# A change to a kernel

A Trainium2 kernel in Tile. Each change is traced through the code before it is run; then its result is given, and at the end why.

## The inputs

From the reference program:

~~~python
kernel_name = 'mk_prb_d1_jaxref_r4_1b7da6'
~~~

The reference program's inputs, by name, type and shape:

~~~text
L0_attn_hidden_states: float32 [1, 2048, 1024]
L0_attn_in_proj_w: float32 [10304, 1024]
L0_attn_conv_weight: float32 [6144, 4]
L0_attn_conv_bias: float32 [6144]
L0_attn_dt_bias: float32 [64]
L0_attn_A_log: float32 [64]
L0_attn_D: float32 [64]
L0_attn_norm_weight: float32 [4096]
L0_attn_out_proj_w: float32 [1024, 4096]
L0_ffn_W_base: float32 [1024, 1024]
L0_ffn_b_base: float32 [1024]
L0_ffn_W_router: float32 [8, 1024]
L0_ffn_A: float32 [8, 16, 1024]
L0_ffn_B: float32 [8, 1024, 16]
~~~

## The kernel

This version passes the check below. Parts that the changes do not touch are left out, as marked.

~~~python
from contextlib import ExitStack
import concourse.bass as bass
import concourse.tile as tile
from concourse import mybir
from concourse.masks import make_identity
from concourse._compat import with_exitstack
F32 = mybir.dt.float32
AF = mybir.ActivationFunctionType
ALU = mybir.AluOpType
AX = mybir.AxisListType
L = 2048
DM = 1024
H = 64
HP = 64
G = 8
HG = H // G
INNER = H * HP
NCT = 48
KW = 4
NE = 8
RANK = 16
SCALING = 2.0
EPS = 1e-5
P = 128
TS = 1024
NS = L // TS
TB = 512
Q = 128
NQ = TB // Q
KT = DM // P
KH = KT // 2
NW = 12
PRE = 5
POST = 2
NSM = H + NE + NE * RANK
@with_exitstack
def mamba_lora_kernel(
    ctx: ExitStack,
# ... lines 39 to 48 left out
    w_out: bass.AP,
    w_base: bass.AP,
    b_base: bass.AP,
    lora_b: bass.AP,
    outT: bass.AP,
):
# ... lines 55 to 69 stand in the diff
        tc.keep_in_program_order(nc.tensor.transpose(out, in_, ident))
    ones = const.tile([P, P], F32, name="ones")
    nc.vector.memset(ones, 1.0)
    ident = const.tile([P, P], F32, name="ident")
    make_identity(nc, ident)
    eps = const.tile([P, 1], F32, name="eps")
    nc.vector.memset(eps, EPS)
    x_view = xT.rearrange("(k p) l -> p k l", p=P)
    piece_of = {}
    def load_piece(s, i, tag, pool):
        t = pool.tile([P, KT, 2, Q], F32, tag=tag, name=f"piece_{s}_{i}")
        if s == 0:
            for h in range(2):
                nc.sync.dma_start(
                    t[:, 4 * h : 4 * h + 4].rearrange("p k n q -> p k (n q)"),
                    x_view[:, 4 * h : 4 * h + 4, i * 2 * Q : (i + 1) * 2 * Q],
                )
        else:
            for n in range(2):
                at = s * TS + n * TB + i * Q
                nc.sync.dma_start(t[:, :, n, :], x_view[:, :, at : at + Q])
        piece_of[s, i] = t
    load_piece(0, 0, "rawx", p1)
    load_piece(0, 1, "sg", p1)
    first_w = {}
    for m in range(2):
        for k in range(2):
            what = f"a{m + 1}{k + 1}"
            first_w[what] = wp.tile([P, KH, P], F32, tag="w", name=f"{what}_x0_0")
# ... lines 99 to 109 stand in the diff
    cb = p1.tile([P, NCT], F32, name="cb")
    nc.sync.dma_start(cb, conv_b)
    dsk = p1.tile([P, INNER // P], F32, name="dsk")
    nc.sync.dma_start(dsk, d_skip)
    nw = p1.tile([P, INNER // P], F32, name="nw")
    nc.sync.dma_start(nw, norm_w)
    bb = const.tile([P, KT], F32, name="bb")
    nc.sync.dma_start(bb, b_base)
    ops_of = {}
# ... lines 119 to 130 stand in the diff
            part, part,
            by.unsqueeze(1).to_broadcast([P, part.shape[1], 2 * Q]), alu,
        )
    def pairs_sum(parts):
        a, b = parts[0], parts[2]
        nc.vector.tensor_tensor(a, a, parts[1], ALU.add)
        nc.vector.tensor_tensor(b, b, parts[3], ALU.add)
        nc.vector.tensor_tensor(a, a, b, ALU.add)
        return [a[:, 0, :], a[:, 1, :]]
    def halved(flat, name, pool, tag):
        a, b = (pool.tile([P, 2, 2 * Q], F32, tag=tag, name=f"half_{name}_{j}") for j in range(2))
        nc.vector.tensor_tensor(a, flat[:, 0:2, :], flat[:, 2:4, :], ALU.add)
        nc.vector.tensor_tensor(b, flat[:, 4:6, :], flat[:, 6:8, :], ALU.add)
        nc.vector.tensor_tensor(a, a, b, ALU.add)
        return [a[:, 0, :], a[:, 1, :]]
    def over_channels(of, bank, name):
        ps = ps_one.tile([P, 2 * Q], F32, tag=bank, name=f"ps_{name}")
        for k, part in enumerate(of):
# ... lines 149 to 151 left out
    def ln_first(i):
        flat = piece_of[0, i].rearrange("p k n q -> p k (n q)")
        bank = ("aux", "y", "e", "st")[i]
# ... lines 155 to 159 left out
        ps = over_channels(of, bank, f"mean_0_{i}")
        mean = p2.tile([P, 2 * Q], F32, tag="state", name=f"mean_0_{i}")
        nc.scalar.activation(mean, ps, AF.Copy, scale=1.0 / DM)
# ... lines 163 to 166 left out
                sq = ev.tile([P, 2, 2 * Q], F32, tag="ev", name=f"lsq_0_{i}_{k}")
# ... lines 168 to 174 left out
        ps = over_channels(of, bank, f"var_0_{i}")
        cols = slice((i % 2) * 2 * Q, (i % 2 + 1) * 2 * Q)
        if i % 2 == 0:
            rstd_of[i // 2] = p2.tile([P, TB], F32, tag="xdt", name=f"rstd_{i // 2}")
        std = rstd_of[i // 2][:, cols]
        nc.scalar.activation(std, ps, AF.Sqrt, bias=eps, scale=1.0 / DM)
        nc.vector.reciprocal(std, std)
        yield
        for h, j in enumerate((0, 1) if i < 2 else (6, 2)):
            (nc.gpsimd if i < 2 else nc.vector).tensor_tensor(
                ops_of["x", 0][j][:, :, cols], flat[:, 4 * h : 4 * h + 4, :],
                std.unsqueeze(1).to_broadcast([P, 4, 2 * Q]), ALU.mult,
            )
        yield
    def first_sums():
        b11, b21, b22, t4, t1, t2, b12 = ops_of["x", 0]
        nc.vector.tensor_tensor(t1, b12, b11, ALU.subtract)
        nc.vector.tensor_tensor(t2, b22, t1, ALU.subtract)
        nc.vector.tensor_tensor(t4, b21, t2, ALU.subtract)
        nc.vector.tensor_tensor(b12, b22, b12, ALU.subtract)
    def ln_next(s, i):
        t = piece_of[s, i]
        flat = t.rearrange("p k n q -> p k (n q)")
# ... lines 198 to 204 stand in the diff
        for h in range(2):
            normal(flat[:, 4 * h : 4 * h + 4, :], mean, ALU.subtract)
            for k in (4 * h, 4 * h + 2):
                sq = ev.tile([P, 2, 2 * Q], F32, tag="ev", name=f"lsq_{s}_{i}_{k}")
                nc.scalar.activation(sq, flat[:, k : k + 2, :], AF.Square)
                sqs.append(sq)
            nc.vector.tensor_tensor(sqs[2 * h], sqs[2 * h], sqs[2 * h + 1], ALU.add)
            if h:
# ... lines 213 to 219 stand in the diff
        for h in range(2):
            normal(flat[:, 4 * h : 4 * h + 4, :], std, ALU.mult)
            yield
        b11, b12 = t[:, 0:KH, 0, :], t[:, 0:KH, 1, :]
        b21, b22 = t[:, KH:KT, 0, :], t[:, KH:KT, 1, :]
        cols = slice(i * Q, (i + 1) * Q)
        t4, t1, t2, t3 = (
            ev.tile([P, KH, Q], F32, tag="ev", name=f"t_{s}_{i}_{j}") for j in range(4)
        )
        nc.vector.tensor_tensor(t1, b12, b11, ALU.subtract)
        nc.vector.tensor_tensor(t2, b22, t1, ALU.subtract)
        yield
# ... lines 232 to 238 stand in the diff
    def small_mm(ps, x_of):
        for k in range(KT):
            mm(ps, x_of(k), wsm[:, k, :], start=(k == 0), stop=(k == KT - 1))
    def small(s, i, chunks, sm, home):
        if s not in dt_of:
            dt_of[s] = p2.tile([P, 2 * NQ, H], F32, tag="dt", name=f"dt_{s}")
            tot_of[s] = p2.tile([P, 2 * NQ, H], F32, tag="tot", name=f"tot_{s}")
        nch = sm.shape[1]
        n = f"{s}_{i}"
        def tile(what, shape):
            pool, tag = home[what]
            return pool.tile(shape, F32, tag=tag, name=f"{what}_{n}")
        dt, u, u2, po = (tile(w, [P, nch, H]) for w in ("dtp", "u", "u2", "po"))
        nc.vector.tensor_tensor(
            dt, sm[:, :, 0:H], dtb.unsqueeze(1).to_broadcast([P, nch, H]), ALU.add
# ... lines 254 to 267 left out
        at, ex = tile("at", [P, nch, H]), tile("ex", [P, nch, H])
# ... lines 269 to 271 left out
        ps = ps_one.tile([P, nch, H], F32, tag="st", name=f"ps_tot_{n}")
# ... lines 273 to 277 left out
        da, run = tile("da", [H, nch, Q]), tile("run", [H, nch, Q])
        for c0 in range(0, nch, NQ):
            m = min(NQ, nch - c0)
            ps = ps_one.tile([H, m, Q], F32, tag=("e", "aux")[c0 // NQ], name=f"ps_da_{n}_{c0}")
            for c in range(m):
                transpose(ps[:, c, :], ex[:, c0 + c, :])
            nc.scalar.copy(da[:, c0 : c0 + m, :], ps)
        yield
        for c in range(nch):
            nc.vector.tensor_tensor_scan(
                run[:, c, :], da[:, c, :], zero, 1.0, ALU.mult, ALU.add
            )
        nc.vector.memset(da[:, :, 0:1], 0.0)
        da_d = dram.tile([nch, H, Q], F32, tag=f"da_d_{n}", name=f"da_d_{n}")
        nc.sync.dma_start(da_d.rearrange("c h t -> h c t"), da)
        run_d = dram.tile([nch, H, Q], F32, tag=f"run_d_{n}", name=f"run_d_{n}")
        nc.sync.dma_start(run_d.rearrange("c h t -> h c t"), run)
        for c, of in enumerate(range(2 * NQ)[chunks]):
            decay_d[s, of] = da_d[c], run_d[c]
        yield
# ... lines 298 to 314 stand in the diff
        nc.scalar.activation(m2, m2, AF.Exp)
        nc.vector.tensor_scalar(m1, m2, 1.0, None, ALU.add)
        nc.vector.reciprocal(m1, m1)
        nc.vector.tensor_scalar(m1, m1, SCALING, None, ALU.mult)
        nc.vector.tensor_tensor(m2, m2, m1, ALU.mult)
        nc.vector.tensor_tensor(oh1, oh1, m1.to_broadcast([P, nch, NE]), ALU.mult)
        nc.vector.tensor_tensor(oh2, oh2, m2.to_broadcast([P, nch, NE]), ALU.mult)
        nc.vector.tensor_tensor(oh1, oh1, oh2, ALU.add)
        for c in range(nch):
            hv = sm[:, c, H + NE :].rearrange("p (e r) -> p e r", r=RANK)
            nc.vector.tensor_tensor(
                hv, hv, oh1[:, c, :].unsqueeze(2).to_broadcast([P, NE, RANK]), ALU.mult
            )
        yield
        hw = tile("hw", [P, nch, Q])
        for c0 in range(0, nch, NQ):
            m = min(NQ, nch - c0)
# ... lines 332 to 335 left out
        to = hw_d[:, s * TS : (s + 1) * TS].rearrange("p (c t) -> p c t", t=Q)
        nc.sync.dma_start(to[:, chunks, :], hw)
        yield
    kept = {}
    def left_operands(key, quarters, fresh, t=None):
# ... lines 341 to 348 left out
        def add(what, x, y, alu):
            t[what] = wp.tile([P, KH, P], F32, tag="w", name=f"{what}_{key}")
            nc.gpsimd.tensor_tensor(t[what], t[x], t[y], alu)
            d = dram.tile([P, KH, P], F32, tag=f"{what}_{key}", name=f"{what}_{key}_d")
            nc.sync.dma_start(d, t[what])
            kept[key, what] = d
        load("a11", q11)
        if fresh:
            load("a21", q21)
            load("a22", q22)
            add("s1", "a21", "a22", ALU.add)
            add("s2", "s1", "a11", ALU.subtract)
            load("a12", q12)
            add("s3", "a11", "a21", ALU.subtract)
            add("s4", "a12", "s2", ALU.subtract)
        else:
            load("s2", kept[key, "s2"])
            load("s1", kept[key, "s1"])
            load("a12", q12)
            load("s3", kept[key, "s3"])
# ... lines 369 to 379 stand in the diff
            ps_proj.tile([P, TB], F32, tag="proj", name=f"ps_{t}_{name}") for t in "axy"
        )
        def product(ps, i, first):
            for k in range(KH):
                mm(
                    ps, ws[i - 1][:, k, :], ops[i - 1][:, k, :],
                    start=(first and k == 0), stop=(k == KH - 1), skip_group_check=True,
                )
        def tmp(t):
            return sums.tile([P, TB], F32, tag=f"sum_{t}", name=f"{t}_{name}")
        product(pa, 1, True)
        s1 = tmp("s1")
        nc.scalar.copy(s1, pa)
        yield
        product(px, 6, True)
        s16 = tmp("s16")
        nc.vector.tensor_tensor(s16, px, s1, ALU.add)
        yield
        product(py, 5, True)
        s15 = tmp("s15")
        nc.vector.tensor_tensor(s15, py, s1, ALU.add)
        yield
        product(pa, 2, False)
        quarter(0, 0, pa, None)
        yield
        product(px, 7, False)
        quarter(1, 1, px, s15)
        yield
        product(py, 3, False)
        quarter(0, 1, py, s16)
        yield
        product(px, 4, False)
        quarter(1, 0, px, s1)
        yield
    def plain_pair(key, name, quarters, quarter):
        t = left_operands(key, quarters, True, first_w)
        yield
        for n in range(2):
            for m in range(2):
                ps = ps_proj.tile([P, 2, 2 * Q], F32, tag="proj", name=f"ps_p_{name}")
                for i in range(2):
                    x = piece_of[0, 2 * n + i].rearrange("p k n q -> p k (n q)")
                    for k in range(KT):
                        w = t[f"a{m + 1}{k // KH + 1}"]
                        mm(
                            ps[:, i, :], w[:, k % KH, :], x[:, k, :],
                            start=(i + k == 0), stop=(k == KT - 1), skip_group_check=True,
                        )
                quarter(m, n, ps.rearrange("p a t -> p (a t)"), rstd_of[n], ALU.mult)
                yield
    def stored(to, first_tile, s, func):
        def quarter(m, n, ps, add, alu=ALU.add):
            e = ev.tile([P, TB], F32, tag="ev", name="ev")
            if add is None:
                nc.scalar.activation(e, ps, func)
            else:
                nc.vector.tensor_tensor(e, ps, add, alu)
                if func != AF.Copy:
                    nc.scalar.activation(e, e, func)
            at = s * TS + n * TB
            nc.sync.dma_start(to[:, first_tile + m, at : at + TB], e)
        return quarter
    raw_d = [dram.tile([P, 6, L], F32, tag=f"raw_{g}", name=f"raw_{g}") for g in range(G)]
# ... lines 443 to 454 stand in the diff
            next(p)
            if prev is not None:
                yield from prev
            prev = p
        yield from prev
    def in_pairs():
        for s in range(NS):
            ops = lambda s=s: ops_of["x", s]
            for g in range(G):
                if s and g == 0:
                    load_ops(s)
                for q, (i0, i1) in enumerate(((0, 1), (2, 3), (4, 5))):
                    tis = [4 * g + i if i < 4 else 32 + 8 * (i - 4) + g for i in (i0, i1)]
                    key, name = f"x{g}_{q}", f"x_{s}_{g}_{q}"
                    quarters = halves(*(w_in[32 + t] for t in tis))
                    to = stored(raw_d[g], i0, s, AF.Copy)
                    if s + g + q:
                        yield pair(key, name, quarters, ops, to, s == 0)
                    else:
                        yield plain_pair(key, name, quarters, to)
                for q in range(2):
                    t = 4 * g + 2 * q
                    yield pair(
# ... lines 478 to 510 stand in the diff
        nonlocal done
        left = list(side)
        for i in range(n):
            next(stream)
            done += 1
            take = -(-len(left) // (n - i))
            for step in left[:take]:
                step()
            left = left[take:]
        for step in left:
            step()
    def steps(gen, n):
        return [lambda: next(gen, None) for _ in range(n)]
    xbc_of = {}
    raw_of = {}
    def load_raw(s, g, half):
# ... lines 527 to 529 left out
        at = s * TS + half * TB
# ... lines 531 to 535 left out
        else:
            src = raw_d[g][:, :, at - KW + 1 : at + TB]
# ... lines 538 to 540 left out
    def conv(s, g, half):
# ... lines 542 to 548 left out
        ):
# ... lines 550 to 554 left out
            for i, ti in enumerate(tis):
# ... lines 556 to 560 left out
                if i % 2:
                    two = dst[:, i - 1 : i + 1, :]
# ... lines 563 to 583 left out
    def scan_a(s, g, half, c):
        key = s, g, half, c
# ... lines 586 to 596 left out
        psm = ps_one.tile([P, 2, Q], F32, tag="aux", name=f"ps_cb_{n}")
# ... lines 598 to 608 left out
        pst = ps_one.tile([P, 4, Q], F32, tag="aux", name=f"ps_xt_{n}")
# ... lines 610 to 613 left out
        for h in range(HG):
            at = g * HG + h
# ... lines 616 to 627 left out
    def scan_b(s, g, half, c):
# ... lines 629 to 633 left out
        begins, ends = half == 0 and c == 0, half == 1 and c == NQ - 1
        first = s == 0 and begins
        last = s == NS - 1 and ends
# ... lines 637 to 663 left out
        pss = ps_one.tile([P, HG * HP], F32, tag="st", name=f"ps_st_{n}")
# ... lines 665 to 675 left out
        if ends:
            kept["state", g] = dram.tile([P, HG * HP], F32, tag=f"st_{g}", name=f"st_{g}")
            nc.sync.dma_start(kept["state", g], sv)
    sg_of = {}
    def load_gate(s, g, half):
        sg = p1.tile([P, 4, TB], F32, tag="sg", name=f"sg_{s}_{g}_{half}")
        at = s * TS + half * TB
# ... lines 683 to 698 left out
    def norm_mean(s, g, half):
        y = y_of[s, g, half]
        ps = ps_one.tile([P, TB], F32, tag="aux", name=f"ps_nv_{s}_{g}_{half}")
        mm(ps, ones, y[:, 0, :], start=True, stop=True)
        std = p1.tile([P, TB], F32, tag="rms", name=f"rms_{s}_{g}_{half}")
        nc.scalar.activation(std, ps, AF.Sqrt, bias=eps, scale=1.0 / (4 * P))
        norm_of[s, g, half] = std
    def norm_gate(s, g, half):
        xg, std = xbc_of[s, g, half][0], norm_of[s, g, half]
        nc.vector.reciprocal(std, std)
        yield
        for j in range(4):
            nc.vector.scalar_tensor_tensor(
                xg[:, j, :], xg[:, j, :], nw[:, 4 * g + j : 4 * g + j + 1], std,
                ALU.mult, ALU.mult,
            )
        yield
        at = s * TS + half * TB
        for j in (0, 2):
            two = xg[:, j : j + 2, :]
# ... lines 719 to 730 stand in the diff
    nc.vector.tensor_scalar(na, na, -1.0, None, ALU.mult)
    lns = [ln_first(i) for i in range(NQ)]
    sm0 = p1.tile([P, 2 * NQ, NSM], F32, tag="y", name="sm_0")
    def small_first(i):
        for c in range(2 * i, 2 * i + 2):
            ps = ps_one.tile(
                [P, NSM], F32, tag=("y", "e", "st", "aux")[c % 4], name=f"ps_sm_0_{c}"
            )
            lo, hi = (0, 1) if i < 2 else (6, 2)
            cols = slice((c % NQ) * Q, (c % NQ + 1) * Q)
            small_mm(ps, lambda k: ops_of["x", 0][hi if k >= KH else lo][:, k % KH, cols])
            nc.scalar.copy(sm0[:, c, :], ps)
    for i in (0, 0, 1, 1, 0, 1, 2):
        next(lns[i])
    next(stream)
    next(lns[2])
# ... lines 747 to 762 left out
    home = {
        "dtp": (p2, "xdt"), "u": (p2, "ecp"), "u2": (p2, "ecp"), "po": (p2, "xdt"),
        "at": (p2, "ecp"), "ex": (p1, "xdd"), "da": (p1, "es"), "run": (p2, "dab"),
        "hw": (p2, "bc"),
    }
    later = small(0, 0, slice(0, 2 * NQ), sm0, home)
    next(later)
    blank = [lambda: None]
    one = lambda: next(later, None)
    products(14, blank * 7 + [one, one, one] + blank * 2 + [one] + blank)
    blocks = [(s, g, h) for s in range(NS) for g in range(G) for h in range(2)]
    load_raw(*blocks[0])
    load_decays(*blocks[0], 0)
    products(14, steps(conv(*blocks[0]), 7))
    load_decays(*blocks[0], 1)
    for _ in scan_a(*blocks[0], 0):
        pass
    done = 7 * PRE
# ... lines 781 to 797 stand in the diff
        prev = blocks[b - 1] if b else None
        nxt = blocks[b + 1] if b + 1 < len(blocks) else None
        i, stage = divmod(b - 2, 3)
# ... lines 801 to 806 stand in the diff
            follow = (*blk, c + 1) if c + 1 < NQ else (*nxt, 0) if nxt else None
            second = (*blk, c + 2) if c + 2 < NQ else (*nxt, c + 2 - NQ) if nxt else None
            side = []
            if c == 0 and nxt:
                side += [lambda: load_raw(*nxt)]
            if after == 0 and c == 1:
                load_piece(*piece, "sg", p1)
                ln = ln_next(*piece)
            if after == 0 and c == 2:
                side += steps(ln, 2)
            if after == 0 and c == 3:
                side += steps(ln, 4)
            if after == 1 and c in (0, 2, 3):
                side += steps(rest, 1)
            if c in (1, 2) and nxt:
                if c == 1:
                    conv_steps = conv(*nxt)
# ... lines 824 to 829 stand in the diff
            if c == 0 and prev:
                norm_mean(*prev)
            scan_b(*blk, c)
            if second:
                load_decays(*second)
            next(a, None)
            if c == 0 and prev:
                out = norm_gate(*prev)
                parts[1:4] = [[*p, lambda: next(out, None)] for p in parts[1:4]]
                parts[3] += [lambda: next(out, None)] * 2
            if c == NQ - 1:
                sq = norm_squares(*blk)
                parts[1] += steps(sq, 2)
                parts[2] += steps(sq, 1)
            products(1, parts[1])
            next(a, None)
            products(1, parts[2])
            products(1, parts[3])
            next(a, None)
            if after == 0 and c == 1:
                next(ln)
            for i in range(4, n):
                products(1, parts[i])
            if after == 0 and c == 2:
                next(ln)
# ... lines 855 to 861 stand in the diff
                nc.scalar.copy(sm, ps)
                rest = small(*piece, slice(piece[1], 2 * NQ, NQ), sm, home)
                load_gate(*blk)
            if (after, c) in ((1, 1), (2, 0)):
                next(rest)
# ... lines 867 to 952 stand in the diff
    from concourse.bass_utils import run_bass_kernel_spmd
    v = {k.split("_", 2)[2] if k.startswith("L0_attn_") else k[3:]: np.asarray(a) for k, a in inputs.items()}
    def out_major(w):
        o, i = w.shape
        return w.reshape(o // P, P, i // P, P).transpose(0, 3, 2, 1)
    w_in = v["in_proj_w"]
    n_big = INNER + NCT * P
    small = np.concatenate(
        [w_in[n_big:], v["ffn_W_router"], v["ffn_A"].reshape(NE * RANK, DM)], axis=0
    )
    arrays = {
        "xT": v["hidden_states"][0].T,
        "w_in": out_major(w_in[:n_big]),
        "w_small": small.reshape(NSM, KT, P).transpose(2, 1, 0),
        "conv_w": v["conv_weight"].reshape(NCT, P, KW).transpose(1, 0, 2),
        "conv_b": v["conv_bias"].reshape(NCT, P).T,
        "dt_bias": v["dt_bias"].reshape(1, H),
# ... lines 970 to 976 stand in the diff
    }
    arrays = {f"in_{k}_dram": np.ascontiguousarray(a) for k, a in arrays.items()}
    nc = bacc.Bacc("TRN2", target_bir_lowering=False, num_devices=1)
    args = [
        nc.dram_tensor(k, a.shape, mybir.dt.from_np(a.dtype), kind="ExternalInput").ap()
        for k, a in arrays.items()
    ]
    args.append(nc.dram_tensor("out_0_dram", (DM, L), F32, kind="ExternalOutput").ap())
    with tile.TileContext(nc) as tc:
        mamba_lora_kernel(tc, *args)
    r = run_bass_kernel_spmd(nc, [arrays], core_ids=[0])
    return np.ascontiguousarray(np.asarray(r.results[0]["out_0_dram"]).T)[None]
~~~

## The check

Each version is built for the chip and then run in the instruction-level simulator with its race detector on. The run must end, and the outputs must be finite and agree with the reference within bounds. A version can fail by a data race, a semaphore race, a deadlock, NaN or inf, wrong values, a read of memory that it has not written, or a refusal by the build. The simulator fills memory that was never written with NaN and refuses most reads of bytes that still belong to an earlier tile. Tile gives a tile its slot at its first write; tiles of one tag take their slots in the order in which the code first writes them, while other ready work may be reordered; a deadlock over slots is found when the kernel is built.

## Change 1, to the kernel above

~~~diff
--- before.py
+++ after.py
@@ -55,15 +55,18 @@
     nc = tc.nc
     dram = ctx.enter_context(tc.tile_pool(name="dram", bufs=1, space=bass.MemoryType.DRAM))
     const = ctx.enter_context(tc.tile_pool(name="const", bufs=1))
-    op = ctx.enter_context(tc.tile_pool(name="op", bufs=1))
-    wp = ctx.enter_context(tc.tile_pool(name="wp", bufs=NW))
-    ev = ctx.enter_context(tc.tile_pool(name="ev", bufs=4))
-    sums = ctx.enter_context(tc.tile_pool(name="sums", bufs=1))
+    in_ctx = ExitStack()
+    op = in_ctx.enter_context(tc.tile_pool(name="op", bufs=1, side="right"))
+    wp = in_ctx.enter_context(tc.tile_pool(name="wp", bufs=NW, side="right"))
+    ev = in_ctx.enter_context(tc.tile_pool(name="ev", bufs=4, side="right"))
+    sums = in_ctx.enter_context(tc.tile_pool(name="sums", bufs=1, side="right"))
     ps_proj = ctx.enter_context(tc.tile_pool(name="ps_proj", bufs=4, space=bass.MemoryType.PSUM))
     ps_one = ctx.enter_context(tc.tile_pool(name="ps_one", bufs=1, space=bass.MemoryType.PSUM))
     scan_ctx = ExitStack()
     p1 = scan_ctx.enter_context(tc.tile_pool(name="p1", bufs=1))
     p2 = scan_ctx.enter_context(tc.tile_pool(name="p2", bufs=2))
+    ln_ctx = ExitStack()
+    lp = ln_ctx.enter_context(tc.tile_pool(name="lp", bufs=1))
     def mm(*args, **kw):
         tc.keep_in_program_order(nc.tensor.matmul(*args, **kw))
     def transpose(out, in_):
@@ -99,11 +102,11 @@
             nc.sync.dma_start(first_w[what], w_in[32 + m, :, k * KH : (k + 1) * KH, :])
     load_piece(0, 2, "xg", p2)
     load_piece(0, 3, "xg", p2)
-    wsm = p1.tile([P, KT, NSM], F32, name="wsm")
+    wsm = lp.tile([P, KT, NSM], F32, name="wsm")
     nc.sync.dma_start(wsm, w_small)
-    dtb = p1.tile([P, H], F32, name="dtb")
+    dtb = lp.tile([P, H], F32, name="dtb")
     nc.sync.dma_start(dtb, dt_bias.to_broadcast([P, H]))
-    na = p1.tile([P, H], F32, name="na")
+    na = lp.tile([P, H], F32, name="na")
     nc.sync.dma_start(na, a_log.to_broadcast([P, H]))
     cw = p1.tile([P, NCT, KW], F32, name="cw")
     nc.sync.dma_start(cw, conv_w)
@@ -119,12 +122,15 @@
     def op_tile(j, name):
         return op.tile([P, KH, TB], F32, tag=f"op{j}", name=name)
     ops_of["x", 0] = [op_tile(j, f"op_{j}_0") for j in range(7)]
-    xop_d = [dram.tile([P, KH, TB], F32, tag=f"xop_{j}", name=f"xop_{j}") for j in range(7)]
+    xop_d = [
+        [dram.tile([P, KH, TB], F32, tag=f"xop_{s}_{j}", name=f"xop_{s}_{j}") for j in range(7)]
+        for s in range(NS)
+    ]
     def load_ops(s):
         ops = [None] * 7
         for j in (0, 5, 4, 1, 6, 2, 3):
-            ops[j] = op_tile(j, f"op_{j}_{s}")
-            nc.sync.dma_start(ops[j], xop_d[j])
+            ops[j] = op_tile(j, f"op_{j}_{s}_again")
+            nc.sync.dma_start(ops[j], xop_d[s][j])
         ops_of["x", s] = ops
     def normal(part, by, alu):
         nc.vector.tensor_tensor(
@@ -198,7 +204,7 @@
         of = halved(flat, f"{s}_{i}", ev, "ev")
         yield
         ps = over_channels(of, "st", f"mean_{s}_{i}")
-        mean = p2.tile([P, 2 * Q], F32, tag="lnst", name=f"mean_{s}_{i}")
+        mean = lp.tile([P, 2 * Q], F32, tag="lnmean", name=f"mean_{s}_{i}")
         nc.scalar.activation(mean, ps, AF.Copy, scale=1.0 / DM)
         yield
         sqs = []
@@ -213,7 +219,7 @@
                 nc.vector.tensor_tensor(sqs[0], sqs[0], sqs[2], ALU.add)
             yield
         ps = over_channels([sqs[0][:, 0, :], sqs[0][:, 1, :]], "st", f"var_{s}_{i}")
-        std = p2.tile([P, 2 * Q], F32, tag="lnst", name=f"std_{s}_{i}")
+        std = lp.tile([P, 2 * Q], F32, tag="lnstd", name=f"std_{s}_{i}")
         nc.scalar.activation(std, ps, AF.Sqrt, bias=eps, scale=1.0 / DM)
         nc.vector.reciprocal(std, std)
         yield
@@ -232,7 +238,7 @@
         nc.vector.tensor_tensor(t4, b21, t2, ALU.subtract)
         nc.vector.tensor_tensor(t3, b22, b12, ALU.subtract)
         for j, src in enumerate((b11, b21, b22, t4, t1, t2, t3)):
-            nc.sync.dma_start(xop_d[j][:, :, cols], src)
+            nc.sync.dma_start(xop_d[s][j][:, :, cols], src)
         yield
     dt_of, tot_of, decay_d = {}, {}, {}
     hw_d = dram.tile([P, L], F32, tag="hw_d", name="hw_d")
@@ -298,17 +304,17 @@
         lg = sm[:, :, H : H + NE]
         rank_b = rank.unsqueeze(1).to_broadcast([P, nch, NE])
         def best(src, name):
-            m = p1.tile([P, nch, 1], F32, tag=f"m_{name}", name=f"m_{name}_{n}")
+            m = lp.tile([P, nch, 1], F32, tag=f"m_{name}", name=f"m_{name}_{n}")
             nc.vector.tensor_reduce(m, src, AX.X, ALU.max)
-            oh = p1.tile([P, nch, NE], F32, tag=f"oh_{name}", name=f"oh_{name}_{n}")
+            oh = lp.tile([P, nch, NE], F32, tag=f"oh_{name}", name=f"oh_{name}_{n}")
             nc.vector.tensor_tensor(oh, src, m.to_broadcast([P, nch, NE]), ALU.is_equal)
             nc.vector.tensor_tensor(oh, oh, rank_b, ALU.mult)
-            f = p1.tile([P, nch, 1], F32, tag="first", name=f"first_{name}_{n}")
+            f = lp.tile([P, nch, 1], F32, tag="first", name=f"first_{name}_{n}")
             nc.vector.tensor_reduce(f, oh, AX.X, ALU.max)
             nc.vector.tensor_tensor(oh, oh, f.to_broadcast([P, nch, NE]), ALU.is_equal)
             return m, oh
         m1, oh1 = best(lg, "a")
-        rest = p1.tile([P, nch, NE], F32, tag="rest", name=f"rest_{n}")
+        rest = lp.tile([P, nch, NE], F32, tag="rest", name=f"rest_{n}")
         nc.vector.scalar_tensor_tensor(rest, oh1, -3.0e38, lg, ALU.mult, ALU.add)
         m2, oh2 = best(rest, "b")
         nc.vector.tensor_tensor(m2, m2, m1, ALU.subtract)
@@ -369,11 +375,9 @@
             load("s4", kept[key, "s4"])
             load("a22", q22)
         return t
-    def pair(key, name, quarters, ops, quarter, fresh, early=None):
+    def pair(key, name, quarters, ops, quarter, fresh):
         t = left_operands(key, quarters, fresh)
         ws = [t[i] for i in ("a11", "a12", "s4", "a22", "s1", "s2", "s3")]
-        if early:
-            early()
         yield
         ops = ops()
         pa, px, py = (
@@ -443,12 +447,8 @@
     gate_d = [dram.tile([P, 4, L], F32, tag=f"gate_{g}", name=f"gate_{g}") for g in range(G)]
     y_d = [dram.tile([P, 4, L], F32, tag=f"y_{g}", name=f"y_{g}") for g in range(G)]
     base_d = dram.tile([P, KT, L], F32, tag="base", name="base_d")
-    first_d = dram.tile([P, KT, L], F32, tag="first", name="first_d")
     def halves(w0, w1):
         return w0[:, 0:KH, :], w0[:, KH:KT, :], w1[:, 0:KH, :], w1[:, KH:KT, :]
-    def out_quarters(kb, dp):
-        w0, w1 = w_out[2 * kb, dp], w_out[2 * kb + 1, dp]
-        return w0[:, 0], w1[:, 0], w0[:, 1], w1[:, 1]
     def ahead(pairs):
         prev = None
         for p in pairs:
@@ -478,33 +478,16 @@
                         f"g{g}_{q}", f"g_{s}_{g}_{q}", halves(w_in[t], w_in[t + 1]), ops,
                         stored(gate_d[g], 2 * q, s, AF.Silu), s == 0,
                     )
+        for s in range(NS - 1, -1, -1):
+            if s < NS - 1:
+                load_ops(s)
             for q in range(4):
                 yield pair(
-                    f"b{q}", f"b_{s}_{q}", halves(w_base[2 * q], w_base[2 * q + 1]), ops,
-                    stored(base_d, 2 * q, s, AF.Copy), s == 0,
+                    f"b{q}", f"b_{s}_{q}", halves(w_base[2 * q], w_base[2 * q + 1]),
+                    lambda s=s: ops_of["x", s], stored(base_d, 2 * q, s, AF.Copy),
+                    s == NS - 1,
                 )
-        kb_ops(0, 0, op, "op")
-        for dp in range(4):
-            yield pair(
-                f"o0_{dp}", f"o_0_0_{dp}", out_quarters(0, dp), lambda: ops_of[0, 0],
-                stored(first_d, 2 * dp, 0, AF.Copy), True,
-            )
-    def kb_ops(s, kb, pool, tag):
-        b = [[None] * 2 for _ in range(2)]
-        for k, n, j in ((0, 0, 0), (0, 1, 6), (1, 1, 2), (1, 0, 1)):
-            b[k][n] = pool.tile([P, KH, TB], F32, tag=f"{tag}{j}", name=f"yop_{s}_{kb}_{j}")
-            at = s * TS + n * TB
-            nc.sync.dma_start(b[k][n], y_d[2 * kb + k][:, :, at : at + TB])
-        t1, t2, t4 = (
-            pool.tile([P, KH, TB], F32, tag=f"{tag}{j}", name=f"yop_{s}_{kb}_{j}")
-            for j in (4, 5, 3)
-        )
-        nc.vector.tensor_tensor(t1, b[0][1], b[0][0], ALU.subtract)
-        nc.vector.tensor_tensor(t2, b[1][1], t1, ALU.subtract)
-        nc.vector.tensor_tensor(b[0][1], b[1][1], b[0][1], ALU.subtract)
-        nc.vector.tensor_tensor(t4, b[1][0], t2, ALU.subtract)
-        ops_of[s, kb] = [b[0][0], b[1][0], b[1][1], t4, t1, t2, b[0][1]]
-    N_IN = NS * (5 * G + 4) + 4
+    N_IN = NS * (5 * G + 4)
     stream = ahead(in_pairs())
     done = 0
     def products(n, side):
@@ -719,12 +702,47 @@
             nc.vector.tensor_tensor(two, two, sg_of[s, g, half][:, j : j + 2, :], ALU.mult)
             nc.sync.dma_start(y_d[g][:, j : j + 2, at : at + TB], two)
             yield
+    w2_d = [
+        dram.tile([7, 7, P, 2, KH, P], F32, tag=f"w2_{p}", name=f"w2_{p}") for p in range(2)
+    ]
+    def out_sums(pool, i):
+        p, q, kt = i // 8, i // 4 % 2, i % 4
+        t = pool.tile([P, 7, 4, P], F32, tag="wo", name=f"wo_{i}")
+        x = pool.tile([P, 7, P], F32, tag="wox", name=f"wox_{i}")
+        def add(out, a, b, alu):
+            nc.gpsimd.tensor_tensor(out, a, b, alu)
+        def store(j, src):
+            nc.sync.dma_start(w2_d[p][:, j, :, q, kt, :].rearrange("i c o -> c i o"), src)
+        yield
+        nc.sync.dma_start(t[:, 0:4], w_out[p, q, kt])
+        yield
+        add(t[:, 5], t[:, 0], t[:, 3], ALU.subtract)
+        add(t[:, 3], t[:, 3], t[:, 2], ALU.add)
+        yield
+        add(t[:, 4], t[:, 3], t[:, 0], ALU.subtract)
+        add(t[:, 6], t[:, 1], t[:, 4], ALU.subtract)
+        store(0, t[:, :, 0])
+        store(1, t[:, :, 1])
+        store(3, t[:, :, 3])
+        yield
+        add(x, t[:, :, 0], t[:, :, 2], ALU.subtract)
+        store(6, x)
+        yield
+        add(t[:, :, 2], t[:, :, 2], t[:, :, 3], ALU.add)
+        store(4, t[:, :, 2])
+        yield
+        add(t[:, :, 0], t[:, :, 2], t[:, :, 0], ALU.subtract)
+        store(5, t[:, :, 0])
+        yield
+        add(t[:, :, 1], t[:, :, 1], t[:, :, 0], ALU.subtract)
+        store(2, t[:, :, 1])
+        yield
     here = p1.tile([P, HG * Q], F32, name="here")
     for h in range(HG):
         nc.gpsimd.tensor_copy(here[:, h * Q : (h + 1) * Q], ident)
-    zero = p1.tile([H, Q], F32, name="zero")
+    zero = lp.tile([H, Q], F32, name="zero")
     nc.gpsimd.memset(zero, 0.0)
-    rank = p1.tile([P, NE], F32, name="rank")
+    rank = lp.tile([P, NE], F32, name="rank")
     for e in range(NE):
         nc.gpsimd.memset(rank[:, e : e + 1], float(NE - e))
     nc.scalar.activation(na, na, AF.Exp)
@@ -781,17 +799,13 @@
     n_slots = len(blocks) * NQ
     total = 7 * (N_IN - POST)
     slot = 0
-    first_of_last = n_slots - 3 * NQ
-    plan = [
-        (0, 7 * PRE), (n_slots // 2 - NQ, 7 * (5 * G + 4 + 3) + 2),
-        (first_of_last, 7 * (NS * 5 * G + 4 - 2) + 2), (n_slots, total),
-    ]
+    plan = [(0, 7 * PRE), (n_slots // 2 - NQ, 7 * (5 * G + 5)), (n_slots, total)]
     def target(slot):
         for (s0, p0), (s1, p1_) in zip(plan, plan[1:]):
             if slot <= s1:
                 return p0 + (p1_ - p0) * (slot - s0) // (s1 - s0)
-    home = {w: (p1, w) for w in ("dtp", "u", "u2", "po", "at", "ex", "da", "run")}
-    home["hw"] = p1, "da"
+    home = {w: (lp, w) for w in ("dtp", "u", "u2", "po", "at", "ex", "da", "run")}
+    home["hw"] = lp, "da"
     ln = rest = iter(())
     for b, blk in enumerate(blocks):
         s, g, half = blk
@@ -801,6 +815,12 @@
         piece, after = (1, i), stage
         if not (s == 0 and 0 <= i < NQ):
             piece = after = None
+        if b == 14:
+            ln_ctx.close()
+            wo_ctx = ExitStack()
+            wo = wo_ctx.enter_context(tc.tile_pool(name="wo", bufs=1, reuse_waits="tile"))
+        if 0 <= b - 15 < 16:
+            left_sums = out_sums(wo, b - 15)
         for c in range(NQ):
             slot += 1
             n = target(slot) - done
@@ -824,6 +844,13 @@
                 side += steps(conv_steps, 4)
             if c == 2 and after != 0:
                 side += [lambda: load_gate(*blk)]
+            if b >= 15:
+                side += steps(left_sums, 2)
+            if b == 1 and c < 2:
+                js = range(4) if c == 0 else range(4, 7)
+                side += [
+                    lambda j=j: nc.sync.dma_start(xop_d[0][j], ops_of["x", 0][j]) for j in js
+                ]
             a = scan_a(*follow) if follow else iter(())
             parts = [side[i * len(side) // n : (i + 1) * len(side) // n] for i in range(n)]
             products(1, parts[0])
@@ -855,7 +882,7 @@
             if after == 0 and c == 1:
                 next(ln)
             if after == 0 and c == 3:
-                sm = p1.tile([P, 2, NSM], F32, tag="sm", name=f"sm_{piece[0]}_{piece[1]}")
+                sm = lp.tile([P, 2, NSM], F32, tag="sm", name=f"sm_{piece[0]}_{piece[1]}")
                 ps = ps_one.tile([P, 2, NSM], F32, tag="st", name=f"ps_sm_{piece[1]}")
                 for h in range(2):
                     small_mm(ps[:, h, :], lambda k: piece_of[piece][:, k, h, :])
@@ -867,86 +894,241 @@
     norm_mean(*blocks[-1])
     for _ in norm_gate(*blocks[-1]):
         pass
+    wo_ctx.close()
+    scan_ctx.close()
+    oa = ctx.enter_context(tc.tile_pool(name="oa", bufs=1, reuse_waits="tile"))
+    ow = ctx.enter_context(tc.tile_pool(name="ow", bufs=7, reuse_waits="tile"))
+    ot = ctx.enter_context(tc.tile_pool(name="ot", bufs=5, reuse_waits="tile"))
+    passes = [(s, p) for s in (1, 0) for p in range(2)]
+    units = (1, 2, 5, 7, 6, 3, 4)
+    inner = (1, 6, 5, 2, 7, 3, 4)
+    HT = TB // 2
+    def weights():
+        for t, (s, p) in enumerate(passes):
+            for i in units:
+                for j in inner:
+                    w = ow.tile([P, 2, KH, P], F32, tag="w2", name=f"w2_{t}_{i}_{j}")
+                    slot = (0, 1, 6, 2, 3, 4, 5)[i - 1]
+                    nc.sync.dma_start(w, w2_d[p][slot, j - 1])
+                    yield w
+    w_iter = weights()
+    w_ready = [next(w_iter) for _ in range(2)]
+    places = [{(0, 0): 0, (1, 0): 1, (0, 1): 2, (1, 1): 3, "more": 4}]
+    for _ in passes[1:]:
+        o = places[-1]
+        places.append(
+            {(0, 0): o["more"], (1, 0): o[0, 1], (0, 1): o[1, 0], (1, 1): o[1, 1], "more": o[0, 0]}
+        )
+    quarter_of = {}
+    place_pool = [oa] * 2
+    def load_quarter(t, k, n):
+        if t == len(passes):
+            return
+        s, p = passes[t]
+        place = places[t][k, n]
+        at = s * TS + n * TB
+        parts = []
+        for h in range(2):
+            x = place_pool[place].tile(
+                [P, KH, TB], F32, tag=f"q{place}_{h}", name=f"q_{t}_{k}{n}_{h}"
+            )
+            nc.sync.dma_start(x, y_d[4 * p + 2 * k + h][:, :, at : at + TB])
+            parts.append(x)
+        quarter_of[t, k, n] = parts
+    def level_one(t, out, a, b):
+        out, a, b = (quarter_of[t, *i] for i in (out, a, b))
+        for h in range(2):
+            nc.vector.tensor_tensor(out[h], a[h], b[h], ALU.subtract)
+            yield
+    def level_two(x, name, ops):
+        b11, b12, b21, b22 = (x[h][:, :, n * HT : (n + 1) * HT] for h in range(2) for n in range(2))
+        ops.update({1: b11, 2: b21, 3: b22})
+        for j, a, b in ((5, b12, b11), (6, b22, 5), (7, b22, b12), (4, b21, 6)):
+            ops[j] = ot.tile([P, KH, HT], F32, tag="t2", name=f"t2_{name}_{j}")
+            nc.vector.tensor_tensor(
+                ops[j], a, b if not isinstance(b, int) else ops[b], ALU.subtract
+            )
+            yield
+    where = ((0, 0), (1, 0), (0, 0), (0, 1), (0, 0), (1, 1), (0, 0))
+    ones_of = {
+        1: ((0, 0), (0, 1), (0, 0)), 2: ((0, 1), (1, 1), (0, 1)),
+        3: ((0, 0), (1, 1), (0, 0)), 5: ((0, 0), (1, 0), (0, 0)),
+    }
+    load_quarter(0, 0, 0)
+    w_ready += [next(w_iter) for _ in range(4)]
+    load_quarter(0, 1, 0)
+    lob = oa.tile([P, DM], F32, name="lob")
+    nc.sync.dma_start(lob, lora_b)
+    hw_of = {}
+    def load_hw(s):
+        hw_of[s] = oa.tile([P, TS], F32, tag="hwT", name=f"hwT_{s}")
+        nc.sync.dma_start(hw_of[s], hw_d[:, s * TS : (s + 1) * TS])
+    load_hw(1)
+    for _ in range(7 * POST - 5):
+        next(stream)
+    next_ops = {}
+    for _ in level_two(quarter_of[0, 0, 0], "0_0", next_ops):
+        pass
     for _ in stream:
         pass
-    scan_ctx.close()
-    oo = ctx.enter_context(tc.tile_pool(name="oo", bufs=1))
-    po = ctx.enter_context(tc.tile_pool(name="po", bufs=2))
-    pacc = ctx.enter_context(tc.tile_pool(name="pacc", bufs=9))
+    in_ctx.close()
+    ob = ctx.enter_context(tc.tile_pool(name="ob", bufs=1, side="right", reuse_waits="tile"))
+    oe = ctx.enter_context(tc.tile_pool(name="oe", bufs=2, side="right", reuse_waits="tile"))
+    place_pool += [ob] * 3
+    def by_half(view):
+        return view.rearrange("p (q a m) l -> p a q m l", q=2, a=2)
+    x_half, base_half = by_half(x_view), by_half(base_d)
+    out_half = outT.rearrange("(q a m p) l -> p a q m l", p=P, q=2, a=2)
     acc_of = {}
-    hw_of = {}
-    def load_acc(s, dp):
-        cols = slice(s * TS, (s + 1) * TS)
-        if dp == 0:
-            hw_of[s] = oo.tile([P, TS], F32, tag="hwT", name=f"hwT_{s}")
-            nc.sync.dma_start(hw_of[s], hw_d[:, cols])
-        lob = po.tile([P, 2, P], F32, tag="lob", name=f"lob_{s}_{dp}")
-        nc.sync.dma_start(
-            lob, lora_b[:, 2 * dp * P : (2 * dp + 2) * P].rearrange("p (m o) -> p m o", m=2)
-        )
-        accs = []
+    def span(s, n):
+        return slice(s * TS + n * TB, s * TS + (n + 1) * TB)
+    def load_acc(s, a, n):
+        acc = ob.tile([P, 2, 2, TB], F32, tag=f"acc{a}{n}", name=f"acc_{s}_{a}{n}")
+        for q in range(2):
+            nc.sync.dma_start(acc[:, q], x_half[:, a, q, :, span(s, n)])
+        acc_of[s, a, n] = acc
+    def store_acc(s, a, n):
+        for q in range(2):
+            nc.sync.dma_start(out_half[:, a, q, :, span(s, n)], acc_of[s, a, n][:, q])
+    def finish_acc(s, a, n):
+        acc = acc_of[s, a, n]
+        parts = []
         for m in range(2):
-            d = 2 * dp + m
-            acc = pacc.tile([P, TS], F32, tag="acc", name=f"acc_{s}_{d}")
-            accs.append(acc)
-            nc.sync.dma_start(acc, x_view[:, d, cols])
-        acc_of[s, dp] = accs, lob
-    def add_part(s, dp, src, name):
+            part = oe.tile([P, 2, TB], F32, tag="part", name=f"part_{s}_{a}{n}_{m}")
+            nc.sync.dma_start(part, base_half[:, a, :, m, span(s, n)])
+            parts.append(part)
+            yield
         for m in range(2):
-            d = 2 * dp + m
-            acc = acc_of[s, dp][0][m]
-            part = po.tile([P, TS], F32, tag="part", name=f"part_{name}_{s}_{d}")
-            nc.sync.dma_start(part, src[:, d, s * TS : (s + 1) * TS])
-            nc.vector.tensor_tensor(acc, acc, part, ALU.add)
-    def early(i, s, kb, dp):
-        if (s, kb) in firsts:
-            load_acc(s, dp)
-        elif todo[i - 1] in firsts:
-            add_part(s, dp, base_d, "base")
-        elif s == 0 and todo[i - 2] in firsts:
-            add_part(s, dp, first_d, "first")
-    def add_lora(s, dp):
-        accs, lob = acc_of[s, dp]
+            for q in range(2):
+                d = 4 * q + 2 * a + m
+                ps = ps_one.tile(
+                    [P, TB], F32, tag=("y", "e", "st", "aux")[2 * m + q], name=f"ps_lora_{s}_{d}_{n}"
+                )
+                mm(
+                    ps, lob[:, d * P : (d + 1) * P], hw_of[s][:, n * TB : (n + 1) * TB],
+                    start=True, stop=True,
+                )
+                nc.vector.scalar_tensor_tensor(
+                    acc[:, q, m, :], ps, bb[:, d : d + 1], acc[:, q, m, :], ALU.add, ALU.add
+                )
+                yield
         for m in range(2):
-            d = 2 * dp + m
-            for n in range(2):
-                bank = ("y", "e", "st", "aux")[2 * m + n]
-                ps = ps_one.tile([P, TB], F32, tag=bank, name=f"ps_lora_{s}_{d}_{n}")
-                half = slice(n * TB, (n + 1) * TB)
-                mm(ps, lob[:, m, :], hw_of[s][:, half], start=True, stop=True)
-                nc.vector.scalar_tensor_tensor(
-                    accs[m][:, half], ps, bb[:, d : d + 1], accs[m][:, half],
-                    ALU.add, ALU.add,
-                )
-    todo = [(s, kb) for s in (1, 0) for kb in range(G // 2) if (s, kb) != (0, 0)]
-    firsts = [(1, 0), (0, 1)]
-    def out_pairs():
-        for i, (s, kb) in enumerate(todo):
-            if i == 0:
-                kb_ops(s, kb, oo, "yo")
-            begins = (s, kb) in firsts
-            for dp in range(4):
-                def quarter(m, n, ps, add, s=s, kb=kb, dp=dp, begins=begins):
-                    if begins and m + n == 0:
-                        add_lora(s, dp)
-                    to = acc_of[s, dp][0][m][:, n * TB : (n + 1) * TB]
-                    nc.vector.tensor_tensor(to, to, ps, ALU.add)
-                    if add is not None:
-                        nc.vector.tensor_tensor(to, to, add, ALU.add)
-                    if kb == G // 2 - 1:
-                        at = s * TS + n * TB
-                        row = (2 * dp + m) * P
-                        nc.sync.dma_start(outT[row : row + P, at : at + TB], to)
-                if dp == 1 and i + 1 < len(todo):
-                    kb_ops(*todo[i + 1], *((op, "op") if i % 2 == 0 else (oo, "yo")))
-                yield pair(
-                    f"o{kb}_{dp}", f"o_{s}_{kb}_{dp}", out_quarters(kb, dp),
-                    lambda s=s, kb=kb: ops_of[s, kb],
-                    quarter, s == 1 and kb > 0,
-                    lambda i=i, s=s, kb=kb, dp=dp: early(i, s, kb, dp),
-                )
-    for _ in ahead(out_pairs()):
-        pass
+            nc.vector.tensor_tensor(acc[:, :, m, :], acc[:, :, m, :], parts[m], ALU.add)
+            yield
+    def add_kept(s, kept_sum, *at):
+        acc = acc_of[s, *at]
+        nc.vector.tensor_tensor(acc, acc, kept_sum, ALU.add)
+    load_quarter(0, 0, 1)
+    load_acc(1, 0, 0)
+    load_quarter(0, 1, 1)
+    for a, n in ((0, 1), (1, 1), (1, 0)):
+        load_acc(1, a, n)
+    kept_sum = None
+    for t, (s, p) in enumerate(passes):
+        last = t + 1 == len(passes)
+        for u, i in enumerate(units):
+            ops, next_ops = next_ops, {}
+            side = [[] for _ in range(7)]
+            def at(n, fn, *args):
+                side[n].append(lambda: fn(*args))
+            if u in ones_of:
+                one = level_one(t, *ones_of[u])
+                for n in range(2):
+                    side[n] += steps(one, 1)
+            if u < 6 or not last:
+                t1, u1 = (t, u + 1) if u < 6 else (t + 1, 0)
+                two = level_two(quarter_of[t1, *where[u1]], f"{t1}_{u1}", next_ops)
+                for n in range(2, 6):
+                    side[n] += steps(two, 1)
+            for u0, n, quarter in ((2, 0, (0, 0)), (4, 2, (1, 0)), (6, 1, (0, 1)), (6, 2, (1, 1))):
+                if u == u0:
+                    at(n, load_quarter, t + 1, *quarter)
+            if u == 1:
+                at(2, add_kept, s, kept_sum, 0, 0)
+            if u == 5:
+                at(2, add_kept, s, kept_sum, 0, 1)
+                at(3, add_kept, s, kept_sum, 1, 1)
+                at(4, add_kept, s, kept_sum, 1, 0)
+            if p == 1:
+                for u0, n, quarter in ((2, 0, (0, 0)), (5, 5, (1, 1)), (6, 0, (0, 1))):
+                    if u == u0:
+                        at(n, store_acc, s, *quarter)
+                if not last:
+                    for u0, n, quarter in ((2, 4, (0, 0)), (6, 3, (1, 1)), (6, 5, (0, 1))):
+                        if u == u0:
+                            at(n, load_acc, s - 1, *quarter)
+            elif t and u == 0:
+                at(3, load_acc, s, 1, 0)
+                at(0, load_hw, s)
+            if p == 0 and u in (0, 1, 4, 6):
+                quarter = {0: (0, 0), 1: (0, 1), 4: (1, 1), 6: (1, 0)}[u]
+                fin = finish_acc(s, *quarter)
+                for n in (1, 2, 3, 3, 4, 5, 6, 6):
+                    side[n] += steps(fin, 1)
+            if i == 1:
+                kept_sum = ob.tile([P, 2, 2, TB], F32, tag="kept", name=f"kept_{t}")
+            to_set = [kept_sum] if i == 1 else []
+            to_add = [kept_sum] if i == 6 else [
+                acc_of[s, *x]
+                for x in {2: ((0, 0),), 5: ((0, 1), (1, 1)), 7: ((1, 1), (1, 0)),
+                          3: ((0, 1),), 4: ((1, 0),)}.get(i, ())
+            ]
+            def quarter(m, n, ps, add):
+                cols = slice(n * HT, (n + 1) * HT)
+                for out in to_set:
+                    if add is None:
+                        nc.scalar.copy(out[:, :, m, cols], ps)
+                    else:
+                        nc.vector.tensor_tensor(out[:, :, m, cols], ps, add, ALU.add)
+                if len(to_add) == 2 and add is not None:
+                    e = oe.tile([P, 2, HT], F32, tag="e", name=f"e_{t}_{i}_{m}{n}")
+                    nc.vector.tensor_tensor(e, ps, add, ALU.add)
+                    parts = [e]
+                else:
+                    parts = [ps] if add is None else [ps, add]
+                for out in to_add:
+                    for part in parts:
+                        o = out[:, :, m, cols]
+                        nc.vector.tensor_tensor(o, o, part, ALU.add)
+                if last and i == 4:
+                    a0 = slice(s * TS + n * HT, s * TS + (n + 1) * HT)
+                    for q in range(2):
+                        nc.sync.dma_start(out_half[:, 1, q, m, a0], acc_of[s, 1, 0][:, q, m, cols])
+            pa, px, py = (
+                ps_proj.tile([P, 2, HT], F32, tag="proj", name=f"ps_{k}_w_{t}_{i}") for k in "axy"
+            )
+            def tmp(k):
+                return oe.tile([P, 2, HT], F32, tag=f"sum_{k}", name=f"{k}_{t}_{i}")
+            for n, j in enumerate(inner):
+                w = w_ready.pop(0)
+                ps = {1: pa, 2: pa, 6: px, 7: px, 4: px, 5: py, 3: py}[j]
+                for q in range(2):
+                    for k in range(KH):
+                        mm(
+                            ps[:, q, :], w[:, q, k, :], ops[j][:, k, :],
+                            start=(n < 3 and k == 0), stop=(k == KH - 1), skip_group_check=True,
+                        )
+                more = next(w_iter, None)
+                if more is not None:
+                    w_ready.append(more)
+                if j == 1:
+                    s1 = tmp("s1")
+                    nc.scalar.copy(s1, pa)
+                elif j == 6:
+                    s16 = tmp("s16")
+                    nc.vector.tensor_tensor(s16, px, s1, ALU.add)
+                elif j == 5:
+                    s15 = tmp("s15")
+                    nc.vector.tensor_tensor(s15, py, s1, ALU.add)
+                else:
+                    quarter(
+                        *{2: (0, 0, pa, None), 7: (1, 1, px, s15), 3: (0, 1, py, s16),
+                          4: (1, 0, px, s1)}[j]
+                    )
+                for step in side[n]:
+                    step()
+            if p == 1 and i == 4 and not last:
+                store_acc(s, 1, 0)
 def kernel(**inputs):
     import numpy as np
     import concourse.bacc as bacc
@@ -970,7 +1152,8 @@
         "a_log": v["A_log"].reshape(1, H),
         "d_skip": np.repeat(v["D"], HP).reshape(INNER // P, P).T,
         "norm_w": v["norm_weight"].reshape(INNER // P, P).T,
-        "w_out": v["out_proj_w"].reshape(4, 2, P, G, 4, P).transpose(3, 0, 5, 1, 4, 2),
+        "w_out": v["out_proj_w"].reshape(2, 2, 2, P, 2, 2, 2, 4, P)
+        .transpose(4, 0, 7, 8, 1, 5, 2, 6, 3).reshape(2, 2, 4, P, 4, 4, P)[:, :, :, :, [0, 1, 3, 2]],
         "w_base": out_major(v["ffn_W_base"]),
         "b_base": v["ffn_b_base"].reshape(KT, P).T,
         "lora_b": v["ffn_B"].transpose(0, 2, 1).reshape(NE * RANK, DM),
~~~

### Trace

1. The diff in order.
   - `op`, `wp`, `ev`, `sums` move to `in_ctx` on the right side. `lp` joins on the left.
   - `wsm`, `dtb`, `na`, the two layer-norm statistics, `best`'s tiles, `zero`, `rank` and `sm` move to `lp`.
   - `xop_d` becomes one set per `s`, and `load_ops` reads `xop_d[s][j]`.
   - `early`, `first_d`, `out_quarters` and `kb_ops` go. Base pairs run after both halves, `s` = 1 then 0. `N_IN` becomes 88.
   - `out_sums` builds `w2_d` from `w_out` through pool `wo` during blocks 15 to 30. `plan` and `home` change.
   - Block 1 stores the `s` = 0 operands to DRAM.
   - The output stage becomes a two-level seven-product scheme with pools `oa`, `ow`, `ot`, `ob`, `oe`, and `w_out` is reshaped.

2. Stream count. There are 2·(40+4) = 88 pairs of 7 yields, or 616. `plain_pair` yields 4, and `done = 7 * PRE` counts it as 7. The loop ends at 7·86 = 602, so 14 remain: 7·2−5 = 9, then `for _ in stream`. No `StopIteration` arises. The slopes are 280/60 and 287/68, so n is at least 4 and `parts[3]` exists.

3. Are the `s` = 0 operands right when reloaded? At b = 1, seven DMAs copy `ops_of["x", 0][j]`, after `first_sums` has made entries 3 to 6 into t4, t1, t2, t3. `load_ops(1)` comes near slot 52, far later. `load_ops(0)` writes tag `op0` while the previous pair still has its matmuls to trace. That pair's `lambda s=s` with s = 1 holds the older tiles, and their release includes those readers. The base weights are fresh at s = 1, and s = 0 reads `kept`. This closes.

4. `lp` closing at b = 14. Pieces run at `divmod(b - 2, 3)`, b = 2 to 13. The last printed use is `next(rest)` at stage 2, c = 0, which is b = 13. `rest` gets five advances (three `steps`, two `next`), as `later` does. Some bodies are left out, so uses of `zero` in them cannot be read; its printed use is in `small`.

5. `out_sums`. The transpose gives outer index 2a+k, and `[0, 1, 3, 2]` makes it a11, a12, a22, a21. Then t5 = a11−a21 = s3, t3 = s1, t4 = s1−a11 = s2, t6 = a12−s2 = s4. The lookup `(0, 1, 6, 2, 3, 4, 5)[i - 1]` gives a11, a12, s4, a22, s1, s2, s3, as `ws` orders them. The inner order is a11, a12, a21, a22: stores 0, 1, 3 are direct, 6 is s3, 4 is s1, 5 is s2, 2 is s4. It has eight yields and gets 4·2 advances per block. All the weights are written before use.

6. Space at the end, per partition. `oa`: 4·8192 + 4096 + 4096 = 40960. `ow`: 28672. `ot`: 20480. `ob`: 6·8192 + 4·8192 + 8192 = 90112. `oe`: 2·(4096+2048+3·2048) = 24576. The sum is 204800, plus about 1.2 KB of `const`. The usable space is about 212992, so roughly 6.9 KB is left. The scan-stage total cannot be formed from the printed lines; `wo` (17920) replaces an `lp` of about the same size.

7. Slots. Is `ot` with 5 too few for two sets of four? At u, new 5 takes the spare at n = 2, new 6 and 7 take the slots of 5 and 6 (used at n = 2 and 1), and new 4 at n = 5 takes that of 7 (used at n = 4). Enough. `ow`: 6 ready and 1 in use is 7.

8. First-level operands. u = 1 makes b12−b11 in (0,0) after unit 1; u = 2 makes b22−b12 in (0,1); u = 3 makes b22−t1; u = 5 makes b21−t2. Each matches `where` of the next unit. Pass 1 loads (0,0) into spare place 4 and (1,0) into the old (0,1), whose reader was unit 7 at u = 3. (0,1) goes over the old (1,0), last read at u = 5. This closes. The outer sums are right too: `kept_sum` is p1 at u = 1, p1+p6 at u = 5.

9. PSUM of the output stage. `pa`, `px`, `py` are `[P, 2, HT]` F32: 2·256·4 = 2048 bytes, one bank, with q = 0 in columns 0–255 and q = 1 in 256–511. The matmul has `start=(n < 3 and k == 0)`, with q absent. Does the second start harm the first half?
   - n = 0, j = 1: q = 0 at k = 0 starts, and k = 1 to 3 accumulate p1.
   - Then q = 1, k = 0 has start True. The Trainium skill's PSUM page states that `first_mm` clears the written bits over the whole 2 KiB bank for the quadrants written, data kept. So the bits of columns 0–255 are now clear while p1 stays readable.
   - `nc.scalar.copy(s1, pa)` reads correct data.
   - n = 3, j = 2 into `pa`: q = 0, k = 0 has start False. Its bits are clear, so it overwrites: columns 0–255 hold p2 alone. For q = 1 the bits are set, giving p1+p2.

10. Does anything restore p1? `quarter(0, 0, pa, None)` takes `pa` with no addend. No. Likewise `px`: n = 1 (j = 6) starts both halves, and n = 4 (j = 7) overwrites q = 0 with p7, dropping p6; the next j = 4 then adds to p7. `py` loses p5 under j = 3. The older `plain_pair` uses `start=(i + k == 0)` for just such a shared bank. `mm` keeps program order, so no schedule avoids this, and `skip_group_check=True` keeps a group check from stopping it.

11. Size of the error. In every unit all four inner results of rows q = 0 (the first 512 output channels) lack a product. These feed `kept_sum` and the accumulators. The values are finite but far off for `outT` rows 0 to 511.

12. Remaining places. `finish_acc` has 8 yields and 8 steps. Stores: (0,0) after u = 1, (1,1) after its last add at u = 5 n = 3, (0,1) after u = 5, (1,0) at the end. Each vector instruction has one PSUM input. Slot reuse is ordered by tile releases.

13. Weighing: one certain fault, the second start in a shared bank, deterministic on every schedule. No hang, unwritten read or refusal was found ahead of it. The forecast is that the kernel builds and runs, and then disagrees with the reference in the first half of the output channels.

Verdict before the run: it gives wrong values (chance of passing: 4 in 100).

### Result

The version produced NaN or inf.

~~~text
NonfiniteError: raw_1_155 has 65536 nan elements, 50%
~~~

## Trying a fix

The message counts 65536 NaN elements, 50%, in `raw_1`. 65536 is one `[P, TB]` store, so likely half of a two-row read in `load_raw`, whose lines are left out. In block 1, c = 0, the change puts four operand stores behind `load_raw`. At slot 5 the target goes from 53 to 58, n = 5; five side steps place `load_raw` in `parts[0]`, at `done` = 54. The pair `x1_2` has then traced quarters (0,0) and (1,1); (1,0), row 5 of the first half, comes at 56. A lone side step falls in `parts[4]`, at 58. The read is traced before its write, so no dependency protects it. The repair must trace it at 56 or later; moving the stores to c = 3, where block 1 has no side steps, keeps the plan. Step 9's repeated `start` in a shared bank is mended too.

~~~diff
--- before.py
+++ after.py
@@ -847,6 +847,6 @@
             if b >= 15:
                 side += steps(left_sums, 2)
-            if b == 1 and c < 2:
-                js = range(4) if c == 0 else range(4, 7)
+            if b == 1 and c in (1, 3):
+                js = range(4) if c == 3 else range(4, 7)
                 side += [
                     lambda j=j: nc.sync.dma_start(xop_d[0][j], ops_of["x", 0][j]) for j in js
@@ -1107,5 +1107,5 @@
                         mm(
                             ps[:, q, :], w[:, q, k, :], ops[j][:, k, :],
-                            start=(n < 3 and k == 0), stop=(k == KH - 1), skip_group_check=True,
+                            start=(n < 3 and q + k == 0), stop=(k == KH - 1), skip_group_check=True,
                         )
                 more = next(w_iter, None)
~~~

`load_raw` for group 1 returns to `parts[4]`, at 58 against the 56 needed. Group 2 starts its slot at 91 against 91, group 3 at 128 against 126, and the groups of `s` = 1 at 315 or more against 301 and up, so no other raw read comes early. The operand copies still precede `load_ops`. One start per output bank lets both halves accumulate. The risk left is a fault in the long output stage or in left-out lines, or a numeric bound. Chance of passing: 80 in 100.

The patched version passed the check.

The run confirms that, with both hunks, the check passes; the patched version was not run on a chip. The first hunk cures the early read: four copies move to c = 3, the other three stay at c = 1, and only the early issue of those four is given up. Queueing them ahead of `load_raw` at c = 0 would also serve. The shape of the read in `load_raw` is a guess, marked likely. The counts 54 and 56 also rest on left-out lines: they take `done = 7 * PRE` to mark the end of the fifth pair, which is 32 advances of `stream`, since `plain_pair` gives four. The printed lines show 29 of them, so the other three must stand in lines 747 to 762. The `start` hunk was not tested alone.

## Why change 1 failed

The order of the code decides: Tile tracks dependencies through the accesses already issued, so a read issued before its writer has nothing to wait for. Before the change, the split of `side` put the load behind the last product of its slot. A chip would be harmed too, since `conv` would get whatever DRAM held.

For the output bank the rule is the one of step 9: one start serves both halves, since it clears the bits of the whole bank.

The trace in hindsight. Step 3 stopped too soon. What it says of the copied operands holds, but it never asked what adding them to `side` does to the entry already there. Step 2 had the slopes and "n is at least 4", but did not place `load_raw` against the stores. Printed before the run were `parts = [side[i * len(side) // n : (i + 1) * len(side) // n] for i in range(n)]`, `target`, and the order of `quarter` calls in `pair`.

Step 13's "No hang, unwritten read or refusal was found ahead of it" is therefore no clearance. Its "one certain fault" missed this one, and its forecast and the verdict of wrong values were wrong: the check ended on NaN.

Steps 9 to 11 name a second fault that the PSUM page of the Trainium skill supports. It lies in the output stage, later than this load. The patched version does not have it, having `q + k == 0`. No run shows its effect alone.

To carry over. When entries are added to a list that is cut into parts between producer steps, recompute which part each existing entry lands in, and compare the count of producer steps at that point with the step that writes what the entry reads.
